# A change to a kernel

A Trainium2 kernel in Tile. Each change is traced through the code before it is run; then its result is given, and at the end why.

## The inputs

From the reference program:

~~~python
kernel_name = 'mk_conv_attn_hybrid_d2_conv_nchw128_a236e2'
~~~

The reference program's inputs, by name, type and shape:

~~~text
x: float32 [128, 128, 16, 16]
L0_conv_gamma1: float32 [128]
L0_conv_beta1: float32 [128]
L0_conv_gamma2: float32 [128]
L0_conv_beta2: float32 [128]
L0_conv_w1: float32 [128, 128, 3, 3]
L0_conv_w2: float32 [128, 128, 3, 3]
L0_conv_pat1: float32 [3, 3]
L0_conv_pat2: float32 [3, 3]
L1_attn_fwd_in_proj: float32 [128, 644]
L1_attn_fwd_conv_w: float32 [384, 4]
L1_attn_fwd_conv_b: float32 [384]
L1_attn_fwd_A_log: float32 [4]
L1_attn_fwd_dt_bias: float32 [4]
L1_attn_fwd_D: float32 [4]
L1_attn_fwd_norm_w: float32 [256]
L1_attn_fwd_out_proj: float32 [256, 128]
L1_attn_bwd_in_proj: float32 [128, 644]
L1_attn_bwd_conv_w: float32 [384, 4]
L1_attn_bwd_conv_b: float32 [384]
L1_attn_bwd_A_log: float32 [4]
L1_attn_bwd_dt_bias: float32 [4]
L1_attn_bwd_D: float32 [4]
L1_attn_bwd_norm_w: float32 [256]
L1_attn_bwd_out_proj: float32 [256, 128]
L1_ffn_router_w: float32 [128, 8]
L1_ffn_router_b: float32 [8]
L1_ffn_expert_w: float32 [8, 128, 128]
L1_ffn_expert_b: float32 [8, 128]
~~~

## The kernel

This version passes the check below. Parts that the changes do not touch are left out, as marked.

~~~python
from contextlib import ExitStack
import concourse.bass as bass
import concourse.tile as tile
from concourse import mybir
from concourse.masks import make_identity
from concourse._compat import with_exitstack
F32 = mybir.dt.float32
BF16 = mybir.dt.bfloat16
AF = mybir.ActivationFunctionType
ALU = mybir.AluOpType
AX = mybir.AxisListType
P = 128
NT = 256
EPS = 1e-5
MAGIC = 12582912.0
NLEV = 15.0
NH = 4
HD = 64
DI = NH * HD
DC = DI + 2 * 64
NE = 8
BIG = 1e38
LNMIN = 2.0 ** -60
G = 4
NKEPT = 8
@with_exitstack
def kernel_body(ctx: ExitStack, tc: tile.TileContext, a: dict):
# ... lines 28 to 30 left out
    B = x_d.shape[0]
    NP = B // 2
    NG = B // G
    PSUM = bass.MemoryType.PSUM
    x_c = x_d.rearrange("b c s -> c b s")
    out_c = out_d.rearrange("b c s -> c b s")
    const = ctx.enter_context(tc.tile_pool(name="const", bufs=1))
    wts = ctx.enter_context(tc.tile_pool(name="wts", bufs=1))
    dram = ctx.enter_context(tc.tile_pool(name="dram", bufs=1, space=bass.MemoryType.DRAM))
    o1_d = [dram.tile([P, 2, NT], F32, name=f"o1_{i}", tag=f"o1_{i}") for i in range(NP)]
    y_d = [dram.tile([P, 2, NT], F32, name=f"y_{i}", tag=f"y_{i}") for i in range(NP)]
    g_d = [dram.tile([NE, 4 * P], F32, name=f"gd_{i}", tag=f"gd_{i}") for i in range(4)]
    parts_d = [dram.tile([2, 3, G * NH * 4, 3, P], BF16, name=f"parts_{i}", tag=f"parts_{i}") for i in range(2)]
    ident = const.tile([P, P], F32, name="ident")
    make_identity(nc, ident)
    magic = const.tile([P, 1], F32, name="magic")
    nc.gpsimd.memset(magic, -MAGIC)
    ones = const.tile([P, P], F32, name="ones")
    nc.gpsimd.memset(ones, 1.0)
    def mask(t, chan, step, base):
        nc.gpsimd.affine_select(
            out=t, in_=ones, pattern=[[step, P]], compare_op=ALU.is_ge, fill=0.0,
            base=base, channel_multiplier=chan,
        )
    sums = [const.tile([P, 2, P], F32, name=f"sums{d}") for d in range(2)]
# ... lines 56 to 62 left out
    mhalf = const.tile([P, 8], F32, name="mhalf")
    nc.gpsimd.memset(mhalf, -0.5)
    euler = const.tile([P, 4], F32, name="euler")
    nc.gpsimd.memset(euler, 2.718281828459045)
    desc = const.tile([P, NE], F32, name="desc")
    for e in range(NE):
        nc.gpsimd.memset(desc[:, e : e + 1], float(NE - e))
    heads = const.tile([P, NH], F32, name="heads")
    triple = const.tile([P, 2], F32, name="triple")
# ... lines 72 to 84 left out
    def vec(name, ap):
        t = const.tile([P, 1], F32, name=name)
        nc.sync.dma_start(t, ap.unsqueeze(1))
        return t
    def row(name, ap):
        t = const.tile([P, ap.shape[0]], F32, name=name)
        nc.sync.dma_start(t, ap.partition_broadcast(P))
        return t
    gam1, bet1 = vec("gam1", a["L0_conv_gamma1"]), vec("bet1", a["L0_conv_beta1"])
    gam2, bet2 = vec("gam2", a["L0_conv_gamma2"]), vec("bet2", a["L0_conv_beta2"])
    def rsqrt_eps(out, var, eps):
        nc.vector.tensor_scalar(out, var, eps, None, ALU.add)
        n = out.shape[1]
        half = mhalf[:, :n] if n <= 8 else mhalf[:, 0:1].to_broadcast([P, n])
        return nc.gpsimd.tensor_tensor(out, out, half, ALU.pow)
    CROSS, DIAGONAL = [1, 3, 4, 5, 7], [0, 2, 4, 6, 8]
    def conv_weights(parts, how, setup, w, pat, taps, tag):
        t = setup.tile([P, 9, P], F32, name=f"t_{tag}", tag="t")
        nc.scalar.activation(t, w, AF.Tanh)
        mx = setup.tile([P, 1], F32, name=f"mx_{tag}", tag="mx")
        nc.vector.tensor_reduce(mx, t, AX.XY, ALU.max, apply_absolute_value=True)
        am = setup.tile([P, 1], F32, name=f"am_{tag}", tag="am")
        nc.gpsimd.partition_all_reduce(am, mx, P, bass_isa.ReduceOp.max)
        yield
        nc.vector.tensor_scalar(am, am, 2.0, None, ALU.mult)
        rm = setup.tile([P, 1], F32, name=f"rm_{tag}", tag="rm")
# ... lines 111 to 119 left out
        nc.vector.tensor_tensor(t, w, parts[:, :, 0, :], ALU.subtract)
        nc.vector.tensor_reduce(mx, t, AX.XY, ALU.max, apply_absolute_value=True)
        nc.gpsimd.partition_all_reduce(am, mx, P, bass_isa.ReduceOp.max)
        nc.vector.tensor_scalar(am, am, 0.0, 2.0, ALU.not_equal, ALU.mult)
# ... lines 124 to 130 left out
    def quantise(q, hp):
        nc.vector.tensor_scalar(q, q, 0.0, NLEV, ALU.max, ALU.min)
        nc.vector.tensor_scalar(
            hp[:, :, 1:17, 1:17], q.rearrange("p b (h w) -> p b h w", w=16), MAGIC, MAGIC, ALU.add, ALU.subtract
        )
    def conv3x3(ps, hp, wq, taps, nq):
        passes = [(tap, q) for tap in taps for q in range(nq)]
        for n, (tap, q) in enumerate(passes):
            dy, dx = tap // 3, tap % 3
            nc.tensor.matmul(
                ps, wq[:, tap, q, :], hp[:, :, dy : dy + 16, dx : dx + 16],
                start=(n == 0), stop=(n == len(passes) - 1),
            )
    def by_weights(how, phase, taps):
        some = nc.values_load(how[0:1, 0:1], min_val=0, max_val=2)
        with tc.If(some > 0) as cmp:
            with tc.If(some > 1) as cmp2:
                phase(range(9), 3)
            with cmp2.Else():
                phase(range(9), 1)
        with cmp.Else():
            phase(taps, 1)
    wz = wts.tile([P, 2, DI], F32, name="wz")
    wdt = wts.tile([P, P], F32, name="wdt")
    wx = [wts.tile([P, DC], F32, name=f"wx{d}") for d in range(2)]
    cw = wts.tile([P, 2, 3, 4], F32, name="cw")
    cb = wts.tile([P, 2, 3], F32, name="cb")
    dcol = wts.tile([P, 2, 2], F32, name="dcol")
    wo = [wts.tile([P, 2, P], F32, name=f"wo{d}") for d in range(2)]
    aneg = wts.tile([P, G, NH, 2, 2], F32, name="aneg")
    dtb = wts.tile([P, G, NH, 2, 2], F32, name="dtb")
    rw = wts.tile([P, P], F32, name="rw")
    ew = wts.tile([P, NE, P], F32, name="ew")
    how1 = const.tile([P, 1], mybir.dt.int32, name="how1")
    how2 = const.tile([P, 1], mybir.dt.int32, name="how2")
    pat1, pat2 = row("pat1", a["L0_conv_pat1"]), row("pat2", a["L0_conv_pat2"])
    rb = row("rb", a["L1_ffn_router_b"])
    sc2 = const.tile([P, 1], F32, name="sc2")
    bi2 = const.tile([P, 1], F32, name="bi2")
    ress = ExitStack()
    res = ress.enter_context(tc.tile_pool(name="res", bufs=1))
    wq2 = res.tile([P, 9, 3, P], BF16, name="wq2")
    hpads = [res.tile([P, 2, 18, 18], BF16, name=f"hpad{k}") for k in range(4)]
    for t in hpads:
        nc.gpsimd.memset(t, 0.0)
    onec = res.tile([P, P], F32, name="onec")
    nc.gpsimd.memset(onec, 1.0 / P)
    ares = res.tile([P, B], F32, name="ares")
    bres = res.tile([P, B], F32, name="bres")
    few = {(n, d): res.tile([P, NH], F32, name=f"few_{n}{d}") for n in ("dt_bias", "A_log") for d in range(2)}
    nws = [res.tile([P, 2], F32, name=f"nw{d}") for d in range(2)]
    nc.gpsimd.memset(rw, 0.0)
    nc.gpsimd.memset(wdt, 0.0)
    def load_weights():
        nc.sync.dma_start(rw[:, :NE], a["L1_ffn_router_w"])
        nc.sync.dma_start(ew, a["L1_ffn_expert_w"].rearrange("e d c -> d e c"))
        for d, pre in enumerate(("L1_attn_fwd_", "L1_attn_bwd_")):
            ip = a[pre + "in_proj"]
            nc.sync.dma_start(wz[:, d, :], ip[:, 0:DI])
            halves = [(DI, 0), (DI + 64, 64)] if d == 0 else [(DI + 64, 0), (DI, 64)]
            with nc.allow_non_contiguous_dma(reason="a few columns"):
                nc.sync.dma_start(wdt[:, d * NH : (d + 1) * NH], ip[:, DI + DC : DI + DC + NH])
# ... lines 193 to 210 left out
    def second_weights(pool, psw):
        eb = pool.tile([P, NE, P], F32, name="eb", bufs=1)
        nc.sync.dma_start(eb, a["L1_ffn_expert_b"].partition_broadcast(P))
        yield
        def centre(w, n):
            ps = psw.tile([P, 512], F32, name="cm", tag="cm")
            nc.tensor.matmul(ps[:, :n], onec, w, start=True, stop=True)
            nc.vector.tensor_tensor(w, w, ps[:, :n], ALU.subtract)
        def spread(w, bias, n):
            nc.vector.scalar_tensor_tensor(w, bias, 1.0 / P, w, ALU.mult, ALU.add)
# ... lines 221 to 228 left out
        for d in range(2):
            for into, of in ((dtb, "dt_bias"), (aneg, "A_log")):
                for m in range(G):
                    nc.vector.tensor_copy(into[:, m, :, d, :], few[of, d].unsqueeze(2).to_broadcast([P, NH, 2]))
            for k in range(2):
                nc.vector.tensor_scalar(wo[d][:, k, :], wo[d][:, k, :], nws[d][:, k : k + 1], None, ALU.mult)
# ... lines 235 to 238 left out
    with tc.tile_pool(name="w1p", bufs=1) as w1p:
        grp = w1p.tile([P, P], F32, name="grp")
# ... lines 241 to 249 left out
        sc1 = w1p.tile([P, B], F32, name="sc1")
        bi1 = w1p.tile([P, B], F32, name="bi1")
        wq1 = w1p.tile([P, 9, 3, P], BF16, name="wq1")
        o1st = res.tile([P, NP, 6], F32, name="o1st")
        with tc.tile_pool(name="setup1", bufs=1) as setup, tc.tile_pool(
            name="psa", bufs=1, space=PSUM
        ) as psa:
            w1 = w1p.tile([P, 9, P], F32, name="w1", tag="w")
# ... lines 258 to 261 left out
            for i in range(NP):
                t = res.tile([P, 2, NT], F32, name=f"xr{i}", tag=f"xr{i}")
# ... lines 264 to 266 left out
            w2 = w1p.tile([P, 9, P], F32, name="w2", tag="w")
            nc.sync.dma_start(w2, a["L0_conv_w2"])
            bst = setup.tile([P, B, 6], F32, name="bst")
            junk = setup.tile([P, NT], F32, name="junk")
            def tb(name):
                return setup.tile([P, B], F32, name=name)
# ... lines 273 to 276 left out
            def by_scalar(b):
                return b % 4 == 3 and b < cuts[3]
            def normed(c):
                of = slice(cuts[c], cuts[c + 1])
                var_, gm_, dev_, ga_, qv_, dm_ = (t[:, of] for t in (var, gm, dev, ga, qv, dm))
                nc.vector.reciprocal(ga_, ga_)
                nc.vector.tensor_tensor(dm_, ga_, ga_, ALU.mult)
                nc.vector.tensor_tensor(dm_, dm_, qv_, ALU.mult)
                nc.vector.tensor_scalar(dm_, dm_, -0.5, 1.5, ALU.mult, ALU.add)
                nc.vector.tensor_tensor(ga_, ga_, dm_, ALU.mult)
                nc.vector.scalar_tensor_tensor(bres[:, of], gm_, -1.0, ga_, ALU.mult, ALU.mult)
                nc.vector.tensor_scalar(ares[:, of], ga_, 1.0, None, ALU.add)
                nc.vector.tensor_tensor(dev_, dev_, ga_, ALU.mult)
                nc.vector.tensor_tensor(var_, var_, ga_, ALU.mult)
                nc.vector.tensor_tensor(var_, var_, ga_, ALU.mult)
            for c in range(4):
                of = slice(cuts[c], cuts[c + 1])
                for b in range(B)[of]:
                    x_b = xr[b // 2][:, b % 2, :]
                    if by_scalar(b):
                        nc.scalar.activation(junk, x_b, AF.Copy, accum_out=bst[:, b, 1:2])
                    else:
                        behind = nc.vector.bn_stats(bst[:, b, :], x_b)
                if c > 0:
                    with tc.issue_after(behind.ins):
                        normed(c - 1)
                mean_, var_, dm_, gm_, dev_, qv_, ga_ = (t[:, of] for t in (mean, var, dm, gm, dev, qv, ga))
                mine = [b for b in range(B)[of] if by_scalar(b)]
                if mine:
                    picked = slice(mine[0], cuts[c + 1], 4)
                    nc.vector.tensor_scalar(neg[:, picked], bst[:, picked, 1], -1.0 / NT, None, ALU.mult)
                    nc.vector.tensor_scalar(bst[:, picked, 1], neg[:, picked], -1.0, None, ALU.mult)
                    nc.vector.tensor_scalar(bst[:, picked, 4], neg[:, picked], -1.0, None, ALU.mult)
                    nc.gpsimd.memset(bst[:, picked, 5], 0.0)
                    for b in mine:
# ... lines 312 to 314 left out
                        )
                nc.vector.tensor_tensor(mean_, bst[:, of, 1], bst[:, of, 4], ALU.add)
                nc.vector.tensor_scalar(mean_, mean_, 0.5, None, ALU.mult)
                nc.vector.tensor_tensor(dm_, bst[:, of, 1], bst[:, of, 4], ALU.subtract)
                nc.vector.tensor_tensor(dm_, dm_, dm_, ALU.mult)
                nc.vector.tensor_tensor(var_, bst[:, of, 2], bst[:, of, 5], ALU.add)
                nc.vector.tensor_scalar(dm_, dm_, 0.25, None, ALU.mult)
                nc.vector.scalar_tensor_tensor(var_, var_, 1.0 / NT, dm_, ALU.mult, ALU.add)
                n = cuts[c + 1] - cuts[c]
                gm_ps = psa.tile([P, 512], F32, name=f"gm_ps{c}", tag="gm_ps", bufs=2)[:, :n]
                nc.tensor.matmul(gm_ps, grp, mean_, start=True, stop=True)
                nc.vector.tensor_copy(gm_, gm_ps)
                nc.vector.tensor_tensor(dev_, mean_, gm_, ALU.subtract)
                nc.vector.tensor_tensor(qv_, dev_, dev_, ALU.mult)
                nc.vector.tensor_tensor(qv_, qv_, var_, ALU.add)
                gv_ps = psa.tile([P, 512], F32, name=f"gv_ps{c}", tag="gv_ps", bufs=2)[:, :n]
                nc.tensor.matmul(gv_ps, grp, qv_, start=True, stop=True)
                nc.vector.tensor_scalar(qv_, gv_ps, EPS, None, ALU.add)
                nc.scalar.activation(ga_, qv_, AF.Sqrt)
# ... lines 334 to 337 left out
            bm = setup.tile([P, 1], F32, name="bm")
# ... lines 339 to 343 left out
            bv = setup.tile([P, 1], F32, name="bv")
            nc.vector.tensor_reduce(bv, var, AX.X, ALU.add)
            nc.vector.tensor_scalar(bv, bv, 1.0 / B, None, ALU.mult)
            rs = setup.tile([P, 1], F32, name="rs")
            rsqrt_eps(rs, bv, EPS)
            nc.vector.tensor_scalar(rs, rs, gam1, NLEV, ALU.mult, ALU.mult)
            b15 = setup.tile([P, 1], F32, name="b15")
# ... lines 351 to 354 left out
        def conv1(taps, nq):
            with tc.tile_pool(name="pb", bufs=3) as pb, tc.tile_pool(
                name="psb", bufs=4, space=PSUM
            ) as psb:
                weights = conv_weights(wq2, how2, w1p, w2, pat2, DIAGONAL, "c2")
                def quantised(i):
                    q = pb.tile([P, 2, NT], F32, name=f"q1_{i}", tag="q", bufs=4)
# ... lines 362 to 383 left out
                for i in range(NP):
                    if i + 3 < NP:
                        quantised(i + 3)
                    ps = psb.tile([P, 2, NT], F32, name=f"cv1_{i}", tag="cv")
                    conv3x3(ps, hpads[i % 4], wq1, taps, nq)
                    o1 = kept[i] if i in kept else pb.tile([P, 2, NT], F32, name=f"o1_{i}", tag="o1")
# ... lines 390 to 398 left out
        keptp = kepts.enter_context(tc.tile_pool(name="keptp", bufs=1, side="right"))
        kept = {i: keptp.tile([P, 2, NT], F32, name=f"kept{i}") for i in range(min(NKEPT, NP // 4))}
        by_weights(how1, conv1, CROSS)
    def conv2(taps, nq):
        with tc.tile_pool(name="pc", bufs=6) as pc, tc.tile_pool(
            name="psc", bufs=4, space=PSUM
        ) as psc, tc.tile_pool(name="psw", bufs=2, space=PSUM) as psw:
            mv2 = pc.tile([P, 2], F32, name="mv2", bufs=1)
            nc.vector.bn_aggr(mv2, o1st)
            rs2 = pc.tile([P, 1], F32, name="rs2", bufs=1)
# ... lines 409 to 411 left out
            tmp2 = pc.tile([P, 1], F32, name="tmp2", bufs=1)
# ... lines 413 to 416 left out
            def fetch(i):
                if NP > i and i not in kept:
                    qs[i] = pc.tile([P, 2, NT], F32, name=f"q2_{i}", tag="q")
                    nc.sync.dma_start(qs[i], o1_d[i])
            def quantised(i):
                q = qs.pop(i)
                nc.scalar.activation(q, q, AF.Identity, bias=bi2, scale=sc2)
                quantise(q, hpads[i % 4])
# ... lines 425 to 428 left out
            for i in range(NP):
# ... lines 430 to 433 left out
                ps = psc.tile([P, 2, NT], F32, name=f"cv2_{i}", tag="cv")
# ... lines 435 to 445 left out
            for _ in weights:
                pass
    by_weights(how2, conv2, DIAGONAL)
    ress.close()
    kepts.close()
    late = ctx.enter_context(tc.tile_pool(name="late", bufs=1))
    rows = [late.tile([P, NH, 2, 2, P], BF16, name=f"rows{k}") for k in range(3)]
    cols = [late.tile([P, 2, 2, 2, 3, P], BF16, name=f"cols{k}") for k in range(3)]
    far = late.tile([HD, 1], BF16, name="far")
    def constants():
        nc.gpsimd.memset(far, -1e30)
        none = sm.tile([NR, 3, 3 * P], BF16, name="none", tag="part", bufs=1)
        nc.gpsimd.memset(none[:, :, :P], 0.0)
        for k in range(2):
            nc.sync.dma_start(parts_d[k][1, :, :, 2, :].rearrange("q r l -> r q l"), none[:, :, :P])
        for k in range(3):
            r, c = rows[k], cols[k]
            nc.scalar.copy(r.rearrange("p h d t l -> p h (d t l)"), heads.unsqueeze(2).to_broadcast([P, NH, 4 * P]))
            nc.vector.tensor_copy(
                r[0:HD].rearrange("p h d t (f l) -> p (h d t f) l", l=HD),
                ident[0:HD, 0:HD].unsqueeze(1).to_broadcast([HD, 2 * NH * 2 * 2, HD]),
            )
            nc.vector.tensor_copy(
                c.rearrange("p m d j f l -> p m (d j f l)"), triple.unsqueeze(2).to_broadcast([P, 2, 12 * P])
            )
            for d in range(2):
                for half in range(2):
                    sign = 1 - 2 * d
                    for m in range(2):
                        nc.gpsimd.affine_select(
                            out=c[0:HD, m, d, :, half, :], in_=far.unsqueeze(2).to_broadcast([HD, 2, P]),
                            pattern=[[0, 2], [sign, P]], compare_op=ALU.is_ge, fill=0.0,
                            base=-sign * HD * half - 1, channel_multiplier=-sign,
                        )
    cczs = [[late.tile([P, 2 * NT], F32, name=f"cc{k}_{d}") for d in range(2)] for k in range(2)]
    gts = [late.tile([P, P], F32, name=f"gt{k}") for k in range(2)]
    daz = late.tile([P, 2, P], F32, name="daz")
    lwz = late.tile([P, P], F32, name="lwz")
    for t in (*cczs[0], *cczs[1], *gts, daz, lwz):
        nc.gpsimd.memset(t, 0.0)
    pr = ctx.enter_context(tc.tile_pool(name="pr", bufs=2))
    sm = ctx.enter_context(tc.tile_pool(name="sm", bufs=2))
    ps_ = ctx.enter_context(tc.tile_pool(name="ps", bufs=1, space=PSUM))
    BANKS = {"x": 3, "y": 2, "f": 1, "o": 2}
    def bank(name, tag):
        return ps_.tile([P, 512], F32, name=name, tag=tag, bufs=BANKS[tag])
    def bank4(name, tag):
        return bank(name, tag).rearrange("p (t l) -> p t l", l=P)
    NTL = 2 * G
    NR = NTL * NH * 2
    yts, uTs, xcs, xts, bcs, ccs, zs = {}, {}, {}, {}, {}, {}, {}
    gps, es, ygs, sqs, rrs, t2s, u2Ts, fps, gbs = {}, {}, {}, {}, {}, {}, {}, {}, {}
    def layernorm(src, dst, nm):
        s6 = sm.tile([P, 4, 6], F32, name=f"s6{nm}", tag="s6")
        mv = sm.tile([P, 4, 2], F32, name=f"mv{nm}", tag="mv")
        rstd = sm.tile([P, 4], F32, name=f"rstd{nm}", tag="rstd")
        for t in range(4):
            nc.vector.bn_stats(s6[:, t, :], src[:, t, :])
        for t in range(4):
            nc.vector.bn_aggr(mv[:, t, :], s6[:, t, :])
        nc.vector.tensor_scalar(rstd, mv[:, :, 1], EPS, None, ALU.add)
        yield
        nmr = sm.tile([P, 4], F32, name=f"nmr{nm}", tag="nmr")
        nc.gpsimd.tensor_tensor(rstd, rstd, mhalf[:, :4], ALU.pow)
        nc.gpsimd.tensor_tensor(nmr, mv[:, :, 0], rstd, ALU.mult)
        nc.gpsimd.tensor_scalar(nmr, nmr, -1.0, None, ALU.mult)
        yield
        for t in range(4):
            nc.scalar.activation(
                dst[:, t, :], src[:, t, :], AF.Identity, bias=nmr[:, t : t + 1], scale=rstd[:, t : t + 1]
            )
        yield
    def part_a(i):
        y = pr.tile([P, 4, P], F32, name=f"y{i}", tag="y")
        nc.sync.dma_start(y, y_d[i].rearrange("p b (j l) -> p (b j) l", l=P))
        yield
        yt_ps = bank4(f"yt_ps{i}", "o")
        for t in range(4):
            nc.tensor.transpose(yt_ps[:, t, :], y[:, t, :], ident)
        yield
        yt = yts[i] = pr.tile([P, 4, P], F32, name=f"yt{i}", tag="yt", bufs=5)
        nc.scalar.copy(yt, yt_ps)
        yield
        u = pr.tile([P, 4, P], F32, name=f"u{i}", tag="u", bufs=2)
        yield from layernorm(yt, u, f"a{i}")
        u_ps = bank4(f"u_ps{i}", "o")
        for t in range(4):
            nc.tensor.transpose(u_ps[:, t, :], u[:, t, :], ident)
        yield
        uT = uTs[i] = pr.tile([P, 4 * P], F32, name=f"uT{i}", tag="uT", bufs=4)
        nc.scalar.copy(uT, u_ps.rearrange("p t l -> p (t l)"))
        yield
    def part_c(g):
        def small(nm):
            return sm.tile([P, NR], F32, name=f"{nm}{g}", tag=nm, bufs=1)
        dtr, ex, w1, lw, eq, dt = (small(n) for n in ("dtr", "ex", "w1", "lw", "eq", "dt"))
        by = dtr.rearrange("p (m h d j) -> p m h d j", m=G, h=NH, d=2)
        for k in range(2):
            dt_ps = bank(f"dt_ps{g}_{k}", "o").rearrange("p (b j c) -> p b j c", b=2, j=2)
            for b in range(2):
                for j in range(2):
                    t = 2 * b + j
                    nc.tensor.matmul(
                        dt_ps[:, b, j, :], uTs[2 * g + k][:, t * P : (t + 1) * P], wdt, start=True, stop=True
                    )
            yield
# ... lines 552 to 586 left out
        for d in range(2):
            by_d = lambda t: t.rearrange("p (r d j) -> p r d j", d=2, j=2)[:, :, d, :]
            nc.vector.tensor_tensor(
                by_d(daz[:, d, :NR]), by_d(dt), aneg.rearrange("p m h d j -> p (m h) d j")[:, :, d, :], ALU.mult
            )
        nc.vector.tensor_scalar(lwz[:, :NR], lw, -1.0, None, ALU.mult)
        yield
        r_ps = bank(f"r_ps{g}", "o")
        for d in range(2):
            nc.tensor.matmul(
                r_ps[:, : 2 * P], daz[:, d], sums[d].rearrange("p q l -> p (q l)"), start=(d == 0), stop=False
            )
        nc.tensor.matmul(r_ps[:, P : 2 * P], lwz, ident, start=False, stop=True)
        nc.tensor.matmul(r_ps[:, 2 * P : 3 * P], lwz, ident, start=True, stop=True)
        yield
        left = sm.tile([NR, 3 * P], F32, name=f"left{g}", tag="left", bufs=1)
        part = sm.tile([NR, 3, 3 * P], BF16, name=f"part{g}", tag="part", bufs=1)
        pd, rest = parts_d[g % 2], r_ps[:NR, : 3 * P]
        for q in range(3):
            nc.vector.tensor_copy(part[:, q, :], rest)
            yield
            if q < 2:
                nc.vector.tensor_tensor(left, rest, part[:, q, :], ALU.subtract)
                rest = left
                yield
        for kind, to, of, n in ((0, 1, 0, 2), (0, 0, 0, 1), (1, 0, 2, 1), (1, 1, 2, 1)):
            nc.sync.dma_start(
                pd[kind, :, :, to : to + n, :].rearrange("q r e l -> r q (e l)"), part[:, :, of * P : (of + n) * P]
            )
        yield
# ... lines 617 to 625 left out
                nc.sync.dma_start(
                    ct[first : first + 12, m % 2].rearrange("r d j f l -> r (d j f l)"),
                    pd[kind, m].rearrange("q h r f l -> q h (r f l)"),
                )
            yield
    def part_x(i, d, n):
        ps = bank(f"x_ps{i}_{d}_{n}", "x")
        nc.tensor.matmul(ps, wx[d][:, n * P : (n + 1) * P], uTs[i], start=True, stop=True)
        yield
        if n < 2:
            if (i, d) not in xcs:
                xcs[i, d] = pr.tile([P, 2, 2 * NT], F32, name=f"xc{i}_{d}", tag="xc", bufs=4)
            acc = xcs[i, d][:, n, :]
        else:
            if i not in bcs:
                bcs[i] = pr.tile([P, 2, 2 * NT], F32, name=f"bc{i}", tag="bc")
            acc = bcs[i][:, d, :]
        acc = acc.rearrange("p (b l) -> p b l", l=NT)
        raw = ps.rearrange("p (b l) -> p b l", l=NT)
        nc.scalar.activation(acc, raw, AF.Identity, bias=cb[:, d, n : n + 1], scale=cw[:, d, n, 3:4])
        yield
        for back in range(1, 4):
            to, of = slice(back, NT), slice(0, NT - back)
            if d == 1:
                to, of = of, to
            nc.vector.scalar_tensor_tensor(
                acc[:, :, to], raw[:, :, of], cw[:, d, n, 3 - back : 4 - back], acc[:, :, to],
                ALU.mult, ALU.add,
            )
            yield
    def part_bc(i):
        bc = bcs[i]
        nc.scalar.activation(bc, bc, AF.Silu)
        yield
        cc = ccs[i] = cczs[i % 2]
        nc.sync.dma_start(cc[0][0:64, :], bc[64:128, 0, :])
        nc.sync.dma_start(cc[1][64:128, :], bc[0:64, 1, :])
        yield
    def part_sx(i, d):
        nc.scalar.activation(xcs[i, d], xcs[i, d], AF.Silu)
        yield
    def part_z(i, d, n):
        ps = bank(f"z_ps{i}_{d}_{n}", "x")
        nc.tensor.matmul(ps, wz[:, d, n * P : (n + 1) * P], uTs[i], start=True, stop=True)
        yield
        if (i, d) not in zs:
            zs[i, d] = pr.tile([P, 2, 2 * NT], F32, name=f"z{i}_{d}", tag="z", bufs=3)
        nc.scalar.activation(zs[i, d][:, n, :], ps, AF.Silu)
        yield
    def part_xt(i, d, n):
        ps = bank4(f"xt_ps{i}_{d}_{n}", "o")
        for c in range(4):
            t = 2 * n + c // 2
            nc.tensor.transpose(ps[:, c, :], xcs[i, d][:, c % 2, t * P : (t + 1) * P], ident)
        yield
        if (i, d) not in xts:
            xts[i, d] = pr.tile([P, 4, 2 * P], F32, name=f"xt{i}_{d}", tag="xt", bufs=3)
        nc.scalar.copy(
            xts[i, d][:, 2 * n : 2 * n + 2, :].rearrange("p t c -> p (t c)"), ps.rearrange("p c l -> p (c l)")
        )
        yield
    def part_g(i, d, k):
        tok = lambda s: slice(k * NT + s * P, k * NT + (s + 1) * P)
        g_ps = gps[i, d, k] = bank(f"g_ps{i}_{d}_{k}", "o")
        nc.tensor.matmul(
            g_ps[:, 0:NT], bcs[i][:, d, tok(d)], ccs[i][d][:, k * NT : (k + 1) * NT], start=True, stop=True
        )
        nc.tensor.matmul(
            g_ps[:, NT : NT + P], bcs[i][:, d, tok(1 - d)], ccs[i][d][:, tok(1 - d)], start=True, stop=True
        )
        yield
    def part_s(i, d, k, j):
        r_, c_ = rows[i % 3], cols[i % 3]
        s, t = ((d, d), (d, 1 - d), (1 - d, 1 - d))[j]
        sg = bank(f"sg{i}_{d}_{k}_{j}", "x").rearrange("p (h l) -> p h l", l=P)
        if s == t:
            for half in range(2):
                of = slice(half * HD, half * HD + HD)
                nc.tensor.matmul(sg[:, :, of], c_[:, k, d, s, half, :], r_[:, :, d, t, of], start=True, stop=True)
        else:
            nc.tensor.matmul(sg, c_[:, k, d, s, 2, :], r_[:, :, d, t, :], start=True, stop=True)
        yield
        if (i, d, k) not in es:
            es[i, d, k] = (
                pr.tile([P, NH, 2, P], F32, name=f"e0{i}_{d}_{k}", tag="e0", bufs=4),
                pr.tile([P, NH, P], F32, name=f"e1{i}_{d}_{k}", tag="e1", bufs=4),
            )
        e0, e1 = es[i, d, k]
        nc.scalar.activation(e0[:, :, t, :] if j < 2 else e1, sg, AF.Exp)
        yield
    def part_m(i, d, k):
        e0, e1 = es[i, d, k]
        nc.vector.tensor_tensor(
            e0.rearrange("p h t l -> p h (t l)"), e0.rearrange("p h t l -> p h (t l)"),
            gps[i, d, k][:, 0:NT].unsqueeze(1).to_broadcast([P, NH, NT]), ALU.mult,
        )
        yield
        nc.vector.tensor_tensor(
            e1, e1, gps[i, d, k][:, NT : NT + P].unsqueeze(1).to_broadcast([P, NH, P]), ALU.mult
        )
        yield
    def part_y(i, d, n):
        xc, xt = xcs[i, d], xts[i, d]
        s0, s1 = d, 1 - d
        y_ps = bank(f"y_ps{i}_{d}_{n}", "y").rearrange("p (b l) -> p b l", l=NT)
        for k in range(2):
            e0, e1 = es[i, d, k]
            for q in range(2):
                h = 2 * n + q
                nc.tensor.matmul(
                    y_ps[64 * q : 64 * q + 64, k, :], xt[:, 2 * k + s0, 64 * h : 64 * h + 64],
                    e0[:, h].rearrange("p t l -> p (t l)"), start=True, stop=False,
                )
            for q in range(2):
                h = 2 * n + q
                nc.tensor.matmul(
                    y_ps[64 * q : 64 * q + 64, k, s1 * P : (s1 + 1) * P], xt[:, 2 * k + s1, 64 * h : 64 * h + 64],
                    e1[:, h, :], start=False, stop=True,
                )
        yield
        yg = ygs[i, d, n] = pr.tile([P, 2 * NT], F32, name=f"yg{i}_{d}_{n}", tag="yg", bufs=5)
# ... lines 747 to 752 left out
        sq = sqs[i, d, n] = pr.tile([P, 2 * NT], F32, name=f"sq{i}_{d}_{n}", tag="sq", bufs=4)
        nc.scalar.activation(sq, yg, AF.Square)
        yield
    def part_n(i, d):
        sq = sqs[i, d, 0]
        nc.gpsimd.tensor_tensor(sq, sq, sqs[i, d, 1], ALU.add)
        yield
        n_ps = bank4(f"n_ps{i}_{d}", "o")
        for t in range(4):
            nc.tensor.matmul(n_ps[:, t, :], sq[:, t * P : (t + 1) * P], ones, start=True, stop=True)
        yield
        if i not in rrs:
            rrs[i] = sm.tile([P, 2, 4], F32, name=f"rr{i}", tag="rr")
        nc.vector.tensor_scalar(rrs[i][:, d, :], n_ps[:, :, 0], 1.0 / DI, EPS, ALU.mult, ALU.add)
        yield
    def part_r(i):
        rr = rrs[i].rearrange("p d t -> p (d t)")
        nc.gpsimd.tensor_tensor(rr, rr, mhalf, ALU.pow)
        yield
    def part_o(i, k):
        o_ps = bank(f"o_ps{i}_{k}", "o")
        for j in range(2):
            t = 2 * k + j
            for d in range(2):
                for n in range(2):
                    nc.tensor.matmul(
                        o_ps[:, (2 * j + d) * P : (2 * j + d + 1) * P], ygs[i, d, n][:, t * P : (t + 1) * P],
                        wo[d][:, n, :], start=(n == 0), stop=(n == 1),
                    )
        yield
        if i not in t2s:
            t2s[i] = pr.tile([P, 4, P], F32, name=f"t2{i}", tag="t2", bufs=3)
        for d in range(2):
            for j in range(2):
                t = 2 * k + j
                nc.vector.scalar_tensor_tensor(
                    t2s[i][:, t, :], o_ps[:, (2 * j + d) * P : (2 * j + d + 1) * P], rrs[i][:, d, t : t + 1],
                    (yts if d == 0 else t2s)[i][:, t, :], ALU.mult, ALU.add,
                )
        yield
    def part_e(i):
        u2 = pr.tile([P, 4, P], F32, name=f"u2{i}", tag="u", bufs=2)
        yield from layernorm(t2s[i], u2, f"b{i}")
        u2_ps = bank4(f"u2_ps{i}", "o")
        for t in range(4):
            nc.tensor.transpose(u2_ps[:, t, :], u2[:, t, :], ident)
        yield
        u2T = u2Ts[i] = pr.tile([P, 4 * P], F32, name=f"u2T{i}", tag="u2T", bufs=3)
        nc.scalar.activation(u2T, u2_ps.rearrange("p t l -> p (t l)"), AF.Identity, bias=1.0)
        yield
        r_ps = bank(f"rt_ps{i}", "o")
        for t in range(4):
            nc.tensor.matmul(
                r_ps[:, t * P : (t + 1) * P], u2T[:, t * P : (t + 1) * P], rw, start=True, stop=True
            )
        yield
        def small8(nm):
            return sm.tile([P, 4, NE], F32, name=f"{nm}{i}", tag=nm)
        def small1(nm):
            return sm.tile([P, 4], F32, name=f"{nm}{i}", tag=nm)
        def bc_e(ap):
            return ap.unsqueeze(2).to_broadcast([P, 4, NE])
        lg = small8("lg")
        gt = gts[i % 2][:, : 4 * NE].rearrange("p (t e) -> p t e", e=NE)
        nc.vector.tensor_copy(lg, r_ps.rearrange("p (t c) -> p t c", c=P)[:, :, :NE])
        yield
# ... lines 819 to 836 left out
        e2, g1 = small1("e2"), small1("g1")
        nc.vector.tensor_tensor(e2, tops[1], tops[0], ALU.subtract)
        yield
        nc.gpsimd.tensor_tensor(e2, euler, e2, ALU.pow)
        yield
        nc.vector.tensor_scalar(g1, e2, 1.0, None, ALU.add)
        yield
        nc.vector.reciprocal(g1, g1)
        yield
        nc.vector.tensor_tensor(e2, e2, g1, ALU.mult)
        yield
        nc.vector.tensor_tensor(gt, sels[0], bc_e(g1), ALU.mult)
        yield
        nc.vector.tensor_tensor(sels[1], sels[1], bc_e(e2), ALU.mult)
        yield
        nc.vector.tensor_tensor(gt, gt, sels[1], ALU.add)
        yield
        gt_ps = bank(f"gt_ps{i}", "o")
        nc.tensor.transpose(gt_ps[:, :P], gts[i % 2], ident)
        yield
        gT = pr.tile([4 * NE, P], F32, name=f"gT{i}", tag="gT")
        nc.scalar.copy(gT, gt_ps[: 4 * NE, :P])
        yield
        nc.sync.dma_start(g_d[i % 4].rearrange("e (t l) -> t e l", l=P), gT)
        yield
    def part_p(i, q):
        gb = pr.tile([P, 2, 4 * P], F32, name=f"gb{i}_{q}", tag="gb", bufs=3)
        nc.sync.dma_start(gb, g_d[i % 4][2 * q : 2 * q + 2, :].partition_broadcast(P))
        yield
        for e in range(2):
            gbs[i, 2 * q + e] = gb[:, e]
            nc.gpsimd.tensor_tensor(gb[:, e], gb[:, e], u2Ts[i], ALU.mult)
            yield
    def part_f(i):
        f_ps = bank(f"f_ps{i}", "f")
        for t in range(4):
            nc.tensor.matmul(
                f_ps[:, t * P : (t + 1) * P], t2s[i][:, t, :], ident, start=(t == 0), stop=False, is_transpose=True
            )
        yield
        for e in range(NE):
            nc.tensor.matmul(f_ps, ew[:, e, :], gbs[i, e], start=False, stop=(e == NE - 1))
            yield
        ob = pr.tile([P, 2, NT], F32, name=f"ob{i}", tag="ob", bufs=1)
        nc.scalar.copy(ob.rearrange("p b s -> p (b s)"), f_ps)
        yield
        nc.sync.dma_start(out_c[:, 2 * i : 2 * i + 2, :], ob)
        yield
    def part_t(i):
        nc.scalar.preload_act_table_set("natural_log_exp_and_others")
        yield
    T = {
        ("a",): [0.0773, 0.0895, 0.1152, 0.2866, 0.3447, 0.4794, 0.4953, 0.5115],
        ("c",): [
            1.4709, 1.5225, 1.5731, 1.6594, 1.7098, 1.7751, 1.7801, 1.8040, 1.8079, 1.8309, 1.8542, 1.8594,
            1.9139, 1.9270, 1.9323, 1.9709, 2.0549, 2.2383, 2.3648, 2.4555, 2.5636, 2.5771, 2.8047, 2.9326,
            2.9591, 3.1958, 3.3130, 3.3131, 4.1355, 4.1893,
        ],
        ("t",): [3.6635],
        ("x", 0, 2): [2.4693, 2.5057, 2.5934, 2.5972, 2.5984],
        ("x", 0, 0): [2.1661, 2.2763, 2.4457, 2.4862, 2.5014],
        ("x", 0, 1): [2.6018, 2.6937, 2.7181, 2.7588, 2.8003],
        ("x", 1, 2): [2.8997, 2.9367, 2.9373, 3.0152, 3.0293],
        ("x", 1, 0): [2.9802, 3.0015, 3.1146, 3.1362, 3.1518],
        ("x", 1, 1): [3.2863, 3.3092, 3.3641, 3.3704, 3.3905],
        ("bc",): [3.4178, 3.4667],
        ("sx", 0): [2.9714],
        ("sx", 1): [3.5025],
        ("z", 0, 0): [3.2114, 3.2933],
        ("z", 0, 1): [3.4975, 3.5653],
        ("z", 1, 0): [3.3125, 3.4208],
        ("z", 1, 1): [3.5685, 3.5821],
        ("xt", 0, 0): [3.0438, 3.0552],
        ("xt", 0, 1): [3.3605, 3.4527],
        ("xt", 1, 0): [3.6676, 3.7471],
        ("xt", 1, 1): [3.8466, 3.8846],
        ("g", 0, 0): [3.7660],
        ("s", 0, 0, 0): [3.6873, 3.7772],
        ("s", 0, 0, 1): [3.7508, 3.7854],
        ("s", 0, 0, 2): [3.8420, 3.8432],
        ("m", 0, 0): [3.8517, 3.8548],
        ("g", 0, 1): [3.9427],
        ("s", 0, 1, 0): [3.5860, 3.6728],
        ("s", 0, 1, 1): [3.8506, 3.9139],
        ("s", 0, 1, 2): [3.7919, 3.8284],
        ("m", 0, 1): [3.9845, 3.9955],
        ("g", 1, 0): [4.0723],
        ("s", 1, 0, 0): [3.9718, 4.0401],
        ("s", 1, 0, 1): [4.0786, 4.1032],
        ("s", 1, 0, 2): [4.0576, 4.0790],
        ("m", 1, 0): [4.2309, 4.2498],
        ("g", 1, 1): [4.2898],
        ("s", 1, 1, 0): [3.6494, 3.7294],
        ("s", 1, 1, 1): [4.1026, 4.2262],
        ("s", 1, 1, 2): [3.9153, 3.9444],
        ("m", 1, 1): [4.3058, 4.3095],
        ("y", 0, 0): [4.0126, 4.2204, 4.3180, 4.4089],
        ("y", 0, 1): [4.0291, 4.1343, 4.2948, 4.4250],
        ("y", 1, 0): [4.4415, 4.7048, 4.7862, 4.8156],
        ("y", 1, 1): [4.4007, 4.5565, 4.7642, 4.7846],
        ("n", 0): [4.7414, 4.7578, 4.8130],
        ("n", 1): [4.8600, 4.9321, 4.9637],
        ("r",): [4.9642],
        ("o", 0): [4.9857, 5.0427],
        ("o", 1): [4.9997, 5.0508],
        ("e",): [
            5.0510, 5.2202, 5.2252, 5.2390, 5.2794, 5.2900, 5.3284, 5.3630, 5.3646, 5.3758, 5.3781, 5.3951,
            5.4117, 5.4132, 5.4233, 5.4552, 5.4561, 5.4691, 5.4826, 5.4906, 5.5973, 5.5985, 5.6126, 5.6739,
            5.6949, 5.6950, 5.7124, 5.7406, 5.7729,
        ],
        ("p", 0): [5.7845, 6.0128, 6.1273],
        ("p", 1): [6.0774, 6.1446, 6.2610],
        ("p", 2): [6.1581, 6.2483, 6.4846],
        ("f",): [6.0920, 6.1605, 6.2981, 6.5482, 6.5709, 6.6493, 6.7506, 6.8279, 6.9171, 7.0523, 7.5749],
        ("p", 3): [6.4896, 6.7491, 6.8564],
    }
    parts = {
        "a": part_a, "c": part_c, "x": part_x, "bc": part_bc, "sx": part_sx, "z": part_z, "xt": part_xt, "g": part_g,
        "s": part_s, "m": part_m, "y": part_y, "n": part_n, "r": part_r, "o": part_o, "e": part_e, "p": part_p,
        "f": part_f, "t": part_t,
    }
    steps = []
    for i in range(NP):
        for (name, *which), times in T.items():
            if name == "c" and i % 2 == 1:
                continue
            stream = parts[name](i // 2 if name == "c" else i, *which)
            steps += [(i + t, len(steps) + n, stream) for n, t in enumerate(times)]
    steps.sort(key=lambda step: step[:2])
    constants()
    with tc.manual_schedule():
        for _, _, stream in steps:
            next(stream)
def kernel(**inputs):
    import numpy as np
    import concourse.bacc as bacc
    from concourse.bass_utils import run_bass_kernel_spmd as run
    x = np.asarray(inputs["x"])
    B, C, H, W = x.shape
    host = {}
    for name, v in inputs.items():
        v = np.asarray(v)
        if name == "x":
            v = v.reshape(B, C, H * W)
        elif name.endswith(("conv_w1", "conv_w2")):
            v = v.transpose(1, 2, 3, 0).reshape(C, 9, C)
        elif name.endswith(("pat1", "pat2")):
            v = v.reshape(9)
        host[name] = np.ascontiguousarray(v)
    nc = bacc.Bacc("TRN2", target_bir_lowering=False, num_devices=1)
    arrays, args = {}, {}
    for name, v in host.items():
        arrays[f"in_{name}"] = v
        args[name] = nc.dram_tensor(f"in_{name}", v.shape, mybir.dt.from_np(v.dtype), kind="ExternalInput").ap()
    args["out"] = nc.dram_tensor("out", (B, C, H * W), F32, kind="ExternalOutput").ap()
# ... lines 992 to 996 left out
~~~

## The check

Each version is built for the chip and then run in the instruction-level simulator with its race detector on. The run must end, and the outputs must be finite and agree with the reference within bounds. A version can fail by a data race, a semaphore race, a deadlock, NaN or inf, wrong values, a read of memory that it has not written, or a refusal by the build. The simulator fills memory that was never written with NaN and refuses most reads of bytes that still belong to an earlier tile. Tile gives a tile its slot at its first write; tiles of one tag take their slots in the order in which the code first writes them, while other ready work may be reordered; a deadlock over slots is found when the kernel is built.

## Change 1, to the kernel above

~~~diff
--- before.py
+++ after.py
@@ -477,16 +477,15 @@
                             pattern=[[0, 2], [sign, P]], compare_op=ALU.is_ge, fill=0.0,
                             base=-sign * HD * half - 1, channel_multiplier=-sign,
                         )
-    cczs = [[late.tile([P, 2 * NT], F32, name=f"cc{k}_{d}") for d in range(2)] for k in range(2)]
     gts = [late.tile([P, P], F32, name=f"gt{k}") for k in range(2)]
     daz = late.tile([P, 2, P], F32, name="daz")
     lwz = late.tile([P, P], F32, name="lwz")
-    for t in (*cczs[0], *cczs[1], *gts, daz, lwz):
+    for t in (*gts, daz, lwz):
         nc.gpsimd.memset(t, 0.0)
     pr = ctx.enter_context(tc.tile_pool(name="pr", bufs=2))
     sm = ctx.enter_context(tc.tile_pool(name="sm", bufs=2))
     ps_ = ctx.enter_context(tc.tile_pool(name="ps", bufs=1, space=PSUM))
-    BANKS = {"x": 3, "y": 2, "f": 1, "o": 2}
+    BANKS = {"x": 2, "y": 2, "o": 4}
     def bank(name, tag):
         return ps_.tile([P, 512], F32, name=name, tag=tag, bufs=BANKS[tag])
     def bank4(name, tag):
@@ -657,9 +656,9 @@
         bc = bcs[i]
         nc.scalar.activation(bc, bc, AF.Silu)
         yield
-        cc = ccs[i] = cczs[i % 2]
-        nc.sync.dma_start(cc[0][0:64, :], bc[64:128, 0, :])
-        nc.sync.dma_start(cc[1][64:128, :], bc[0:64, 1, :])
+        cc = ccs[i] = pr.tile([P, 2 * NT], F32, name=f"cc{i}", tag="cc")
+        nc.sync.dma_start(cc[0:64, :], bc[64:128, 0, :])
+        nc.sync.dma_start(cc[64:128, :], bc[0:64, 1, :])
         yield
     def part_sx(i, d):
         nc.scalar.activation(xcs[i, d], xcs[i, d], AF.Silu)
@@ -684,15 +683,18 @@
             xts[i, d][:, 2 * n : 2 * n + 2, :].rearrange("p t c -> p (t c)"), ps.rearrange("p c l -> p (c l)")
         )
         yield
-    def part_g(i, d, k):
+    def part_g(i, k):
+        g_ps = [bank(f"g_ps{i}_{d}_{k}", "o") for d in range(2)]
         tok = lambda s: slice(k * NT + s * P, k * NT + (s + 1) * P)
-        g_ps = gps[i, d, k] = bank(f"g_ps{i}_{d}_{k}", "o")
-        nc.tensor.matmul(
-            g_ps[:, 0:NT], bcs[i][:, d, tok(d)], ccs[i][d][:, k * NT : (k + 1) * NT], start=True, stop=True
-        )
-        nc.tensor.matmul(
-            g_ps[:, NT : NT + P], bcs[i][:, d, tok(1 - d)], ccs[i][d][:, tok(1 - d)], start=True, stop=True
-        )
+        for s, to, of in ((0, slice(0, NT), slice(k * NT, (k + 1) * NT)), (1, slice(NT, NT + P), None)):
+            for d in range(2):
+                rows_ = slice(HD * d, HD * d + HD)
+                t = tok(d) if s == 0 else tok(1 - d)
+                nc.tensor.matmul(
+                    g_ps[d][:, to], bcs[i][rows_, d, t], ccs[i][rows_, t if of is None else of], start=True, stop=True
+                )
+        for d in range(2):
+            gps[i, d, k] = g_ps[d]
         yield
     def part_s(i, d, k, j):
         r_, c_ = rows[i % 3], cols[i % 3]
@@ -868,7 +870,7 @@
             nc.gpsimd.tensor_tensor(gb[:, e], gb[:, e], u2Ts[i], ALU.mult)
             yield
     def part_f(i):
-        f_ps = bank(f"f_ps{i}", "f")
+        f_ps = bank(f"f_ps{i}", "y")
         for t in range(4):
             nc.tensor.matmul(
                 f_ps[:, t * P : (t + 1) * P], t2s[i][:, t, :], ident, start=(t == 0), stop=False, is_transpose=True
@@ -886,69 +888,67 @@
         nc.scalar.preload_act_table_set("natural_log_exp_and_others")
         yield
     T = {
-        ("a",): [0.0773, 0.0895, 0.1152, 0.2866, 0.3447, 0.4794, 0.4953, 0.5115],
+        ("a",): [0.0849, 1.0753, 1.0997, 1.1368, 1.3229, 1.3320, 1.3553, 1.3811],
         ("c",): [
-            1.4709, 1.5225, 1.5731, 1.6594, 1.7098, 1.7751, 1.7801, 1.8040, 1.8079, 1.8309, 1.8542, 1.8594,
-            1.9139, 1.9270, 1.9323, 1.9709, 2.0549, 2.2383, 2.3648, 2.4555, 2.5636, 2.5771, 2.8047, 2.9326,
-            2.9591, 3.1958, 3.3130, 3.3131, 4.1355, 4.1893,
+            2.1829, 2.3340, 2.3921, 2.4334, 2.5093, 2.5146, 2.5568, 2.6085, 2.6573, 2.6827, 2.7015, 2.7130,
+            2.7338, 2.7389, 2.8564, 2.8842, 3.0607, 3.1090, 3.1573, 3.2173, 3.2950, 3.3395, 3.3965, 3.4933,
+            3.5521, 3.7333, 4.3290, 4.4984, 4.7686, 5.0091,
         ],
-        ("t",): [3.6635],
-        ("x", 0, 2): [2.4693, 2.5057, 2.5934, 2.5972, 2.5984],
-        ("x", 0, 0): [2.1661, 2.2763, 2.4457, 2.4862, 2.5014],
-        ("x", 0, 1): [2.6018, 2.6937, 2.7181, 2.7588, 2.8003],
-        ("x", 1, 2): [2.8997, 2.9367, 2.9373, 3.0152, 3.0293],
-        ("x", 1, 0): [2.9802, 3.0015, 3.1146, 3.1362, 3.1518],
-        ("x", 1, 1): [3.2863, 3.3092, 3.3641, 3.3704, 3.3905],
-        ("bc",): [3.4178, 3.4667],
-        ("sx", 0): [2.9714],
-        ("sx", 1): [3.5025],
-        ("z", 0, 0): [3.2114, 3.2933],
-        ("z", 0, 1): [3.4975, 3.5653],
-        ("z", 1, 0): [3.3125, 3.4208],
-        ("z", 1, 1): [3.5685, 3.5821],
-        ("xt", 0, 0): [3.0438, 3.0552],
-        ("xt", 0, 1): [3.3605, 3.4527],
-        ("xt", 1, 0): [3.6676, 3.7471],
-        ("xt", 1, 1): [3.8466, 3.8846],
-        ("g", 0, 0): [3.7660],
-        ("s", 0, 0, 0): [3.6873, 3.7772],
-        ("s", 0, 0, 1): [3.7508, 3.7854],
-        ("s", 0, 0, 2): [3.8420, 3.8432],
-        ("m", 0, 0): [3.8517, 3.8548],
-        ("g", 0, 1): [3.9427],
-        ("s", 0, 1, 0): [3.5860, 3.6728],
-        ("s", 0, 1, 1): [3.8506, 3.9139],
-        ("s", 0, 1, 2): [3.7919, 3.8284],
-        ("m", 0, 1): [3.9845, 3.9955],
-        ("g", 1, 0): [4.0723],
-        ("s", 1, 0, 0): [3.9718, 4.0401],
-        ("s", 1, 0, 1): [4.0786, 4.1032],
-        ("s", 1, 0, 2): [4.0576, 4.0790],
-        ("m", 1, 0): [4.2309, 4.2498],
-        ("g", 1, 1): [4.2898],
-        ("s", 1, 1, 0): [3.6494, 3.7294],
-        ("s", 1, 1, 1): [4.1026, 4.2262],
-        ("s", 1, 1, 2): [3.9153, 3.9444],
-        ("m", 1, 1): [4.3058, 4.3095],
-        ("y", 0, 0): [4.0126, 4.2204, 4.3180, 4.4089],
-        ("y", 0, 1): [4.0291, 4.1343, 4.2948, 4.4250],
-        ("y", 1, 0): [4.4415, 4.7048, 4.7862, 4.8156],
-        ("y", 1, 1): [4.4007, 4.5565, 4.7642, 4.7846],
-        ("n", 0): [4.7414, 4.7578, 4.8130],
-        ("n", 1): [4.8600, 4.9321, 4.9637],
-        ("r",): [4.9642],
-        ("o", 0): [4.9857, 5.0427],
-        ("o", 1): [4.9997, 5.0508],
+        ("t",): [4.4575],
+        ("x", 0, 2): [3.4069, 3.4449, 3.4818, 3.4991, 3.5142],
+        ("x", 0, 0): [3.3389, 3.3557, 3.3658, 3.3895, 3.4192],
+        ("x", 0, 1): [3.5006, 3.5433, 3.6017, 3.6173, 3.6253],
+        ("x", 1, 2): [3.7677, 3.7842, 3.8857, 3.9086, 3.9214],
+        ("x", 1, 0): [3.9244, 3.9622, 3.9758, 3.9802, 4.0073],
+        ("x", 1, 1): [4.1660, 4.1877, 4.2052, 4.2766, 4.2806],
+        ("bc",): [4.1463, 4.8377],
+        ("sx", 0): [4.2468],
+        ("sx", 1): [4.4389],
+        ("z", 0, 0): [4.1997, 4.2404],
+        ("z", 0, 1): [4.3594, 4.3919],
+        ("z", 1, 0): [4.2890, 4.3521],
+        ("z", 1, 1): [4.4277, 4.4474],
+        ("xt", 0, 0): [4.6784, 4.7550],
+        ("xt", 0, 1): [4.6094, 4.7596],
+        ("xt", 1, 0): [4.5124, 4.6288],
+        ("xt", 1, 1): [4.6290, 4.9006],
+        ("g", 0): [4.8439],
+        ("s", 0, 0, 0): [4.7381, 4.7593],
+        ("s", 0, 0, 1): [4.7657, 4.7680],
+        ("s", 0, 0, 2): [4.7791, 4.7952],
+        ("m", 0, 0): [4.9233, 4.9578],
+        ("s", 1, 0, 0): [5.0290, 5.0304],
+        ("s", 1, 0, 1): [5.0340, 5.0866],
+        ("s", 1, 0, 2): [5.0514, 5.0875],
+        ("m", 1, 0): [5.1189, 5.2020],
+        ("g", 1): [5.0429],
+        ("s", 0, 1, 0): [4.5216, 4.6065],
+        ("s", 0, 1, 1): [4.7987, 4.9005],
+        ("s", 0, 1, 2): [4.9402, 4.9806],
+        ("m", 0, 1): [5.0621, 5.1098],
+        ("s", 1, 1, 0): [4.6539, 4.6649],
+        ("s", 1, 1, 1): [5.1036, 5.1123],
+        ("s", 1, 1, 2): [4.9888, 5.0045],
+        ("m", 1, 1): [5.3377, 5.3451],
+        ("y", 0, 0): [5.2150, 5.2798, 5.3294, 5.4378],
+        ("y", 0, 1): [5.2003, 5.2480, 5.3239, 5.4303],
+        ("y", 1, 0): [5.4960, 5.5576, 5.7044, 5.8186],
+        ("y", 1, 1): [5.3862, 5.4334, 5.7041, 5.8037],
+        ("n", 0): [5.7040, 5.7540, 5.7590],
+        ("n", 1): [5.8489, 5.9359, 5.9716],
+        ("r",): [5.9805],
+        ("o", 0): [5.7929, 6.0173],
+        ("o", 1): [6.0114, 6.0325],
         ("e",): [
-            5.0510, 5.2202, 5.2252, 5.2390, 5.2794, 5.2900, 5.3284, 5.3630, 5.3646, 5.3758, 5.3781, 5.3951,
-            5.4117, 5.4132, 5.4233, 5.4552, 5.4561, 5.4691, 5.4826, 5.4906, 5.5973, 5.5985, 5.6126, 5.6739,
-            5.6949, 5.6950, 5.7124, 5.7406, 5.7729,
+            6.0347, 6.1423, 6.2205, 6.2722, 6.3033, 6.3310, 6.3526, 6.3669, 6.3846, 6.3894, 6.4177, 6.4214,
+            6.4566, 6.4656, 6.4916, 6.5088, 6.5168, 6.5623, 6.5774, 6.7290, 6.7325, 6.7355, 6.8153, 6.8562,
+            6.8604, 6.8868, 6.9631, 6.9851, 6.9921,
         ],
-        ("p", 0): [5.7845, 6.0128, 6.1273],
-        ("p", 1): [6.0774, 6.1446, 6.2610],
-        ("p", 2): [6.1581, 6.2483, 6.4846],
-        ("f",): [6.0920, 6.1605, 6.2981, 6.5482, 6.5709, 6.6493, 6.7506, 6.8279, 6.9171, 7.0523, 7.5749],
-        ("p", 3): [6.4896, 6.7491, 6.8564],
+        ("p", 0): [7.1266, 7.2936, 7.3048],
+        ("p", 1): [7.1267, 7.6794, 7.6976],
+        ("p", 2): [7.5107, 7.9726, 8.0172],
+        ("f",): [7.3274, 7.3434, 7.4166, 7.7003, 7.8571, 7.9726, 8.0377, 8.1134, 8.1688, 8.1967, 8.3291],
+        ("p", 3): [7.7717, 8.0884, 8.1189],
     }
     parts = {
         "a": part_a, "c": part_c, "x": part_x, "bc": part_bc, "sx": part_sx, "z": part_z, "xt": part_xt, "g": part_g,
~~~

### Trace

1. The hunks, in order.
 - `cczs` and its zero memsets go (four 2 KiB-per-partition tiles in `late`).
 - `BANKS`: tag "x" 3→2, "o" 2→4, "f" removed, "y" stays 2; the total is 8.
 - `part_bc`: one `cc` tile [128, 512] F32, pool `pr`, tag "cc", 2 slots, filled by two DMAs.
 - `part_g(i, k)`: both directions at once, K=64 matmuls, two "o" tiles.
 - `part_f`: its bank takes tag "y".
 - `T`: every time is new; ("g", 0) and ("g", 1) replace four g entries.

2. Space. `late` loses 8 KiB per partition and `pr` gains 2 × 2 KiB. PSUM needs 2+2+4 = 8 banks, all 8. The printed code asks for "f" nowhere else.

3. Is `cc` whole before it is read? `cc[0:64, :]` comes from `bc[64:128, 0, :]` and `cc[64:128, :]` from `bc[0:64, 1, :]`; together they cover all 128 partitions and 512 columns. No zeros are needed, because `rows_` limits direction 0 to partitions 0–63 and direction 1 to 64–127. The old rows outside these were zero, so the sum drops only zero terms. Columns: s=0 uses stationary `tok(d)` with moving `k*NT:(k+1)*NT`; s=1 uses `tok(1-d)` for both. These equal the old operands, and `gps[i, d, k]` keeps its keys. Closed.

4. PE legality of `part_g`. Both operands start at partition 0 or 64, which are legal row positions. The Trainium skill's PSUM page warns that different row tiles may not write one bank together. Here d=0 always writes `g_ps[0]` and d=1 `g_ps[1]`, separate tiles and so separate banks. The second `start=True` into a bank clears bits but not data, and the first group there is already complete. Closed by `g_ps[d][:, to]`.

5. Step counts. g has one yield and one time. f has 1+8+1+1 = 11 yields and 11 times. a has 8 of each; bc 2; s 2; x 5; e 29 times as before; c 30 as before. For a single i, no call passes the end of its generator.

6. Order of producers (offsets from i).
 - uT is copied at 1.3811. dt k=0 at 2.1829 and dt k=1 at 2.3921, which needs 1+1.3811 = 2.3811, both follow it.
 - bc: x(0,2) ends at 3.5142, x(1,2) at 3.9214, Silu 4.1463, DMAs 4.8377, g0 4.8439, g1 5.0429.
 - m00 4.9233 follows s002 4.7952; m01 5.0621 follows g1 and s012 4.9806; m10 5.1189 follows s102 5.0875; m11 5.3377 follows s111 5.1123.
 - y(0,·) from 5.2003 follows m01 5.1098; y(1,·) from 5.3862 follows m11 5.3451.
 - n1 5.8489 follows sq 5.8186; r 5.9805 comes before the t2 step at 6.0173.
 - The last c steps (4.3290, 4.4984, 4.7686, 5.0091) hold the scatter, partly left out. If the four serve m=0..3, the first two precede s at 4.5216 and the last two precede 5.5216.

7. A tie: p2's second time and f's sixth are both 7.9726. f's sixth step is e=4 and reads `gbs[i, 4]`, which p2's second step sets and writes. Does f go first? The sort key is `(i + t, len(steps) + n)`. ("p", 2) precedes ("f",) in `T`, so its base is smaller by at least 3, and its n is 1 against 5. p2 goes first. The rest: e0 7.3434 after 7.2936, e1 7.4166 after 7.3048, e2 7.7003 after 7.6794, e3 7.8571 after 7.6976, e5 8.0377 after 8.0172, e6 8.1134 after 8.0884, e7 8.1688 after 8.1189.

8. Tag "y", two slots, with f in it. f occupies phase .3274 until its copy at 8.1967, that is .1967 of the next period. y01 is written at .2003 and y00 at .2150: f was released at .1967, so two slots suffice. f returns at .3274, after the second y steps .2480 and .2798. y11 .3862–.4334 and then y10 .4960–.5576 take turns in the other slot. Where y_ps is last read is in the left-out lines of `part_y`; a last read in the third step would collide (y11 to .7041, y10 wanted at .4960). Three later steps (the last is Square on yg) fit a first one that drains PSUM, but the printed lines do not settle it.

9. Tag "x", two slots. Intervals by phase: z10 .2890–.3521, x00 .3389–.4192, z01 .3594–.3919, x02 .4069–.5142, z11 .4277–.4474, x01 .5006–.6253, s010 .5216–.6065, s110 .6539–.6649, s000 .7381–.7593, s001 .7657–.7680, x12 .7677–.9214, s002 .7791–.7952, s011 .7987–.9005, x10 .9244–.0073, s012 .9402–.9806, s112 .9888–.0045, s100 .0290–.0304, s101 .0340–.0866, s102 .0514–.0875, s111 .1036–.1123, x11 .1660–.2806, z00 .1997–.2404. No three overlap; the tightest is s001 ending at .7680 before s002 at .7791.

10. Tag "o", four slots.
 - .7540: xt01 (to .7596), xt11 (to .9006), xt00 (to .7550), n0: four.
 - .8439: xt11, o0 (.7929–.0173), two g0 tiles: four.
 - .9359: o0, both g0 tiles, n1: four. .9631: g0 d=0 left at .9578, so o0, g0 d=1, n1, gt: four.
 - .0429: g0 d=1 (to .2020) and two g1 tiles. .0753: yt makes four; g1 d=0 leaves at .1098.
 - .1829 to .3553: g1 d=1 (to .3451), one of dt0 or r_ps (alternate i), u2 or rt: at most three, with g0 d=1 gone at .2020.
 Never five, with dt released in c's second step; that line is left out.

11. SBUF tags.
 - yt, 5 slots: 1.0997 to 6.0325, span below 5.
 - bc, 2: 3.4449 to 5.0429. cc, 2: 4.8377 to 5.0429.
 - xc, 4: a new d=0 at 5.3557 needs the old d=0 gone, last y(0,·) second step 5.2798; a new d=1 at 5.9622 follows 5.5576.
 - z, 3: at 5.2404 three are live; at 5.3521 the old d=0 ended by 5.3294.
 - e0, 4: a new one at 5.6065, the last old reader y10 at 5.4960. xt, 3: new at 5.6288, same last reader.
 - gb, 3: at 7.1267 the previous p3 tile (to 7.1688), p0 and p1: three. At 7.7717: p1, p2, p3.
 - sq, yg, u2T, t2, ob each end before their slot is asked for again.

12. Does f inherit stale bits in a "y" bank? `start=(t == 0)` on a 128-row transpose clears the whole bank over all four quadrants, and the next three transposes write other columns before the accumulating matmuls. y's own groups begin with `start=True` on their partitions. Closed.

13. Weighing. No printed line gives a fault. The riskiest new access is f in the two "y" banks beside y11 and y10, closed by f's copy at .1967 before .2003, given an early drain of y_ps in the unprinted lines. The second is the K=64 pair, closed by separate banks. The slot counts fill exactly and never overflow, so a pass is forecast; if it fails, a slot deadlock comes first.

Verdict before the run: it passes the check (chance of passing: 88 in 100).

### Result

The version passed the check. It also gave the right result on a Trainium2 chip.

## Why change 1 passed

A near version produced NaN or inf:

~~~text
output 0 (128, 128, 16, 16): relative error nan (under 2e-2 is asked for); farthest at (0, 0, 0, 0): nan for 1.595544457435608; 4194304 of 4194304 elements are not finite
~~~

From that version to this one (the hunks that bear on the fault; 2 others are left out):

~~~diff
--- before.py
+++ after.py
@@ -889,4 +889,65 @@
         yield
     T = {
+        ("a",): [0.0849, 1.0753, 1.0997, 1.1368, 1.3229, 1.3320, 1.3553, 1.3811],
+        ("c",): [
+            2.1829, 2.3340, 2.3921, 2.4334, 2.5093, 2.5146, 2.5568, 2.6085, 2.6573, 2.6827, 2.7015, 2.7130,
+            2.7338, 2.7389, 2.8564, 2.8842, 3.0607, 3.1090, 3.1573, 3.2173, 3.2950, 3.3395, 3.3965, 3.4933,
+            3.5521, 3.7333, 4.3290, 4.4984, 4.7686, 5.0091,
+        ],
+        ("t",): [4.4575],
+        ("x", 0, 2): [3.4069, 3.4449, 3.4818, 3.4991, 3.5142],
+        ("x", 0, 0): [3.3389, 3.3557, 3.3658, 3.3895, 3.4192],
+        ("x", 0, 1): [3.5006, 3.5433, 3.6017, 3.6173, 3.6253],
+        ("x", 1, 2): [3.7677, 3.7842, 3.8857, 3.9086, 3.9214],
+        ("x", 1, 0): [3.9244, 3.9622, 3.9758, 3.9802, 4.0073],
+        ("x", 1, 1): [4.1660, 4.1877, 4.2052, 4.2766, 4.2806],
+        ("bc",): [4.1463, 4.8377],
+        ("sx", 0): [4.2468],
+        ("sx", 1): [4.4389],
+        ("z", 0, 0): [4.1997, 4.2404],
+        ("z", 0, 1): [4.3594, 4.3919],
+        ("z", 1, 0): [4.2890, 4.3521],
+        ("z", 1, 1): [4.4277, 4.4474],
+        ("xt", 0, 0): [4.6784, 4.7550],
+        ("xt", 0, 1): [4.6094, 4.7596],
+        ("xt", 1, 0): [4.5124, 4.6288],
+        ("xt", 1, 1): [4.6290, 4.9006],
+        ("g", 0): [4.8439],
+        ("s", 0, 0, 0): [4.7381, 4.7593],
+        ("s", 0, 0, 1): [4.7657, 4.7680],
+        ("s", 0, 0, 2): [4.7791, 4.7952],
+        ("m", 0, 0): [4.9233, 4.9578],
+        ("s", 1, 0, 0): [5.0290, 5.0304],
+        ("s", 1, 0, 1): [5.0340, 5.0866],
+        ("s", 1, 0, 2): [5.0514, 5.0875],
+        ("m", 1, 0): [5.1189, 5.2020],
+        ("g", 1): [5.0429],
+        ("s", 0, 1, 0): [4.5216, 4.6065],
+        ("s", 0, 1, 1): [4.7987, 4.9005],
+        ("s", 0, 1, 2): [4.9402, 4.9806],
+        ("m", 0, 1): [5.0621, 5.1098],
+        ("s", 1, 1, 0): [4.6539, 4.6649],
+        ("s", 1, 1, 1): [5.1036, 5.1123],
+        ("s", 1, 1, 2): [4.9888, 5.0045],
+        ("m", 1, 1): [5.3377, 5.3451],
+        ("y", 0, 0): [5.2150, 5.2798, 5.3294, 5.4378],
+        ("y", 0, 1): [5.2003, 5.2480, 5.3239, 5.4303],
+        ("y", 1, 0): [5.4960, 5.5576, 5.7044, 5.8186],
+        ("y", 1, 1): [5.3862, 5.4334, 5.7041, 5.8037],
+        ("n", 0): [5.7040, 5.7540, 5.7590],
+        ("n", 1): [5.8489, 5.9359, 5.9716],
+        ("r",): [5.9805],
+        ("o", 0): [5.7929, 6.0173],
+        ("o", 1): [6.0114, 6.0325],
+        ("e",): [
+            6.0347, 6.1423, 6.2205, 6.2722, 6.3033, 6.3310, 6.3526, 6.3669, 6.3846, 6.3894, 6.4177, 6.4214,
+            6.4566, 6.4656, 6.4916, 6.5088, 6.5168, 6.5623, 6.5774, 6.7290, 6.7325, 6.7355, 6.8153, 6.8562,
+            6.8604, 6.8868, 6.9631, 6.9851, 6.9921,
+        ],
+        ("p", 0): [7.1266, 7.2936, 7.3048],
+        ("p", 1): [7.1267, 7.6794, 7.6976],
+        ("p", 2): [7.5107, 7.9726, 8.0172],
+        ("f",): [7.3274, 7.3434, 7.4166, 7.7003, 7.8571, 7.9726, 8.0377, 8.1134, 8.1688, 8.1967, 8.3291],
+        ("p", 3): [7.7717, 8.0884, 8.1189],
     }
     parts = {
~~~

The version rests on `T`. Under `tc.manual_schedule()` the only late-stage work is `for _, _, stream in steps: next(stream)`, and `steps` is built from `T`. The near version's `T` holds no entry, so `steps` is empty, no part runs, and `nc.sync.dma_start(out_c[:, 2 * i : 2 * i + 2, :], ob)` is never issued. 128 · 128 · 16 · 16 = 4194304, and the message counts exactly 4194304 non-finite elements: the output was never written and kept its NaN fill. That rule comes from the check's text and the code. The two left-out hunks are not printed, so what they change is not known; with `steps` empty, no line inside a part runs, and the missing output needs no other cause.

With `T` filled, one place is the shared tag "y", with a margin of .0183. `f` of one index copies out at 8.1967, phase .1967, and y00, beside y01, wants a slot at 5.2150, phase .2150. Tags "x" with two slots and "o" with four fill but never overflow. The K=64 pair is sound because `g_ps` holds one bank per direction, as the Trainium skill's PSUM page asks of different row tiles. Both halves of `cc` are written before `rows_` reads them. The near run tests none of these.

The trace in hindsight. The forecast was right. Steps 8 to 10 decided it: recounted, tags "x", "y" and "o" stay within 2, 2 and 4.

Step 9 is false in "the tightest is s001 ending at .7680 before s002 at .7791": that margin is .0111, while s002 ends at .7952 and s011 starts at .7987 beside x12, a margin of .0035. Its count of no three overlapping stands.

Step 6 (dt k=1 at 2.3921, the four scatters), step 8 (early drain of `y_ps`), step 10 (dt release) and step 11 (last reads of `xc` and `z`) rested on left-out lines. The pass settles the doubt about a slot deadlock over "y".

To carry over. When a change rewrites a hand-made schedule table and the PSUM slots per tag, lay every tile's first write and last read on one period and count live tiles per tag; check too that the table still issues the step that writes the output.
